# A change to a kernel

A Trainium2 kernel in raw Bass for eight cores. Each change is traced through the code before it is run; then its result is given, and at the end why.

## The inputs

From the reference program:

~~~python
kernel_name = 'mk_adaln_d1_jaxref_r8_c58ec4'
~~~

The reference program's inputs, by name, type and shape, before any split over the cores:

~~~text
L0_attn_x: float32 [8, 512, 128]
L0_attn_wq: float32 [1024, 128]
L0_attn_wk: float32 [1024, 128]
L0_attn_wv: float32 [1024, 128]
L0_attn_wo: float32 [128, 1024]
L0_ffn_g_shared: float32 [128]
L0_ffn_W1_s: float32 [2, 128, 512]
L0_ffn_b1_s: float32 [2, 512]
L0_ffn_W2_s: float32 [2, 512, 128]
L0_ffn_b2_s: float32 [2, 128]
L0_ffn_g_routed: float32 [128]
L0_ffn_W1_r: float32 [8, 128, 512]
L0_ffn_b1_r: float32 [8, 512]
L0_ffn_W2_r: float32 [8, 512, 128]
L0_ffn_b2_r: float32 [8, 128]
L0_ffn_centroids: float32 [128, 8]
L0_c: float32 [8, 128]
L0_wmod: float32 [128, 768]
~~~

## The kernel

This version passes the check below. Parts that the changes do not touch are left out, as marked.

~~~python
from contextlib import ExitStack
import concourse.bass as bass
from concourse import mybir
F32 = mybir.dt.float32
F32R = mybir.dt.float32r
ACT = mybir.ActivationFunctionType
ALU = mybir.AluOpType
AX = mybir.AxisListType
CORES = 8
P = 128
SEQ, C = 512, 128
CHUNKS, DH = 16, 64
PAIRS = CHUNKS // 2
GT = SEQ // CHUNKS
NPOS = GT * CHUNKS
GROUPS = SEQ // GT
QUADS, GQ = SEQ // P, P // GT
IT = NPOS // P
KQ = GQ * IT
TILES = QUADS * KQ
E_S, E_R, HID = 2, 8, 512
E = E_S + E_R
HT = HID // P
TOPK = 2
EPS_LN = 1e-5
EPS_RMS = float(2.0 ** -23)
EULER = 2.718281828459045
RING_S, RING_T, RING_P = 3, 2, 6
RING_H, RING_G, RING_Y, RING_W = 2, 4, 3, 2
EARLY = 6
T_LAG = 5
QK_AT, V_AT, Y_AT = (0, 4, 8, 12), (3, 7, 11, 15), (12, 13, 14, 15)
PV_AT = (12, 13, 13, 14, 16, 16, 17, 17)
O_AT = 18
TAIL, LAST_TAIL = 32, 77
LAST = 97
HALF_SEQ = SEQ // 2
E_HALVED = E_S + 1
UNITS = ([(e, h, t, HALF_SEQ) for t in (0, HALF_SEQ) for e in range(E_HALVED) for h in range(HT)]
         + [(e, h, 0, SEQ) for e in range(E_HALVED, E) for h in range(HT)])
NU, NA = len(UNITS), E_HALVED * HT
MOD_AT, MOD_STEP, SPLIT_AT, WARM = 3, 2, 14, 20
A_AT = (67, 74, 75) + tuple(range(77, 97))
ROUTE_STEP = 13
W2_LAG, SEL, Y_LAG, END = 4, -3, 5, 9
GATES_AT = NA + 9
SUMS = 1 + E_R
LOW = 32
def end_of(s):
    return NA + (E_S + s) * HT - 1
def sum_of(e):
    return max(0, e - E_S + 1)
def chain(eng, sem):
    seen = [0]
    def link(ins):
        seen[0] += 1
        ins.then_inc(sem, 1)
        eng.wait_ge(sem, seen[0])
    return link
def program(nc, dram):
    with ExitStack() as ctx:
        sem = lambda name: ctx.enter_context(nc.semaphore(name))
        sb = lambda name, shape, dt=F32: ctx.enter_context(nc.sbuf_tensor("t_" + name, shape, dt))
        psum = lambda name: ctx.enter_context(nc.psum_tensor(name, [P, 512], F32))
        ident, lower = sb("ident", [P, P]), sb("lower", [P, E_R, E_R])
        x, hT = sb("x", [P, QUADS, C]), sb("hT", [P, QUADS, P])
        mod = sb("mod", [P, 4, C])
        modT = sb("modT", [P, 3])
        unH, unL = sb("unH", [P, SEQ], F32R), sb("unL", [P, SEQ], F32R)
        wq, wk, wv, wo = (sb(name, [P, CHUNKS * DH]) for name in ("wq", "wk", "wv", "wo"))
# ... lines 71 to 76 left out
        wmod = raw[:].rearrange("p r k n -> p (r k n)")[:, 0:6 * C]
        stats, mv, rstd = sb("stats", [P, 6]), sb("mv", [P, QUADS, 2]), sb("rstd", [P, QUADS])
        sign, signT = sb("sign", [P, 2, C]), sb("signT", [P, 1])
        Q, KH, KL = (sb(name, [P, 2, GQ, NPOS], F32R) for name in ("Q", "KH", "KL"))
        V = sb("V", [P, 2, GQ, IT, DH])
        prob = sb("prob", [P, RING_P, NPOS])
        PT = sb("PT", [P, GQ, IT, NPOS])
        O = sb("O", [P, PAIRS, P])
# ... lines 85 to 87 left out
        euler, minus_half = sb("euler", [P, E_R]), sb("minus_half", [P, 1])
# ... lines 89 to 92 left out
        GH, GL = KH[:, 0], KL[:, 0]
        part, acc = PT[:, 1, 0:3, :], PT[:, 1, 3, :]
        w_late = {"w1H": Q[:, 0], "w1L": Q[:, 1], "w2H": KH[:, 1], "w2L": KL[:, 1]}
        def weights(name, e):
            return w_early[name][:, e, :] if e < EARLY else w_late[name][:, e - EARLY, :]
        bank_s = [psum("bank_s%d" % i) for i in range(RING_S)]
        bank_t = [psum("bank_t%d" % i) for i in range(RING_T)]
        bank_o, bank_qkv, bank_yu = psum("bank_o"), psum("bank_qkv"), psum("bank_yu")
        VW = IT * DH
        ps_y, ps_u = bank_yu[:, 0:C], bank_yu[:, C:2 * C]
        first_qk = (bank_qkv, bank_s[0], bank_s[1], bank_s[2])
        first_v = (bank_yu, bank_t[1], bank_t[0], bank_o)
        ps_mod, ps_modT, ps_z = bank_yu, bank_t[1][:, VW:VW + 3], (bank_o, bank_t[0], bank_t[0], bank_t[0])
        bank_h, bank_y = (bank_s[0], bank_s[1]), (bank_t[0], bank_t[1], bank_o)
        bank_g, bank_x, bank_back = (bank_qkv, bank_s[2]), bank_yu, (bank_yu, bank_s[0])
        c_loaded, small_loaded = sem("c_loaded"), sem("small_loaded")
        wmod_loaded = [sem("wmod_loaded%d" % i) for i in range(2)]
        x_loaded = [sem("x_loaded%d" % q) for q in range(QUADS)]
        wk_loaded = [sem("wk_loaded%d" % i) for i in range(2)]
        wq_loaded, wv_loaded, wo_loaded = sem("wq_loaded"), sem("wv_loaded"), sem("wo_loaded")
        expert_loaded = [sem("expert_loaded%d" % i) for i in range(RING_W)]
        const_ready, exp_c, silu_ready, modT_done, modT_ready, mod_done, mod_out, wq_ready, wo_ready = map(sem, (
            "const_ready", "exp_c", "silu_ready", "modT_done", "modT_ready", "mod_done", "mod_out", "wq_ready",
            "wo_ready"))
        mv_ready, rstd_ready, z_ready, zT_done, h_ready = map(sem, (
            "mv_ready", "rstd_ready", "z_ready", "zT_done", "h_ready"))
        qk_done, part_hi, part_lo, k_copied, v_done, v_ready = map(sem, (
            "qk_done", "part_hi", "part_lo", "k_copied", "v_done", "v_ready"))
        s_done, max_done, exp_done, rden_done, p_scaled, t_done, t_out, pv_done, o_dve, o_act, y_done = map(sem, (
            "s_done", "max_done", "exp_done", "rden_done", "p_scaled", "t_done", "t_out", "pv_done", "o_dve", "o_act",
            "y_done"))
        x_new, mv2_ready, rstd2_ready, u_ready, ms_ready, rr_ready, un_ready, x_out = map(sem, (
            "x_new", "mv2_ready", "rstd2_ready", "u_ready", "ms_ready", "rr_ready", "un_ready", "x_out"))
        unT_done, un_hi, un_lo, logit_done, logit_out, score_exp, cent_ready = map(sem, (
# ... lines 127 to 133 left out
        HALF = (slice(0, DH), slice(DH, P))
        def wait(eng, s, count):
            if count > 0:
                eng.wait_ge(s, count)
        def by_group(rows, bank):
            return bank[rows, :].rearrange("p (c g t) -> p c g t", c=4, g=GQ)
        def into_groups(buf, rows, par, half, odd):
            v = buf[rows, par, :, :].rearrange("p g (c o t) -> p o c g t", o=2, t=GT)
            return v[:, odd, 4 * half:4 * half + 4]
        def o_half(m, p, odd):
            slot = (2 * p + m) % GQ
            return (O[HALF[odd], :, slot * GT:(slot + 1) * GT],
                    bank_o[HALF[m], :].rearrange("p (c o t) -> p o c t", o=2, t=GT)[:, odd])
        def qk_bank(quad, f):
            return first_qk[f] if quad == 0 else bank_qkv
        def v_bank(quad, slot):
            return (first_v[slot] if quad == 0 else bank_qkv)[:, 0:VW]
        def tail_quad(k, offset):
            if k == LAST_TAIL + offset:
                return QUADS - 1
            q, r = divmod(k - TAIL - offset, KQ)
            return q if r == 0 and 0 <= q < QUADS - 1 else None
        def units_at(k):
            return [A_AT.index(k)] if k in A_AT else []
        def g_buffer(u):
            return prob[:, (TILES + u % RING_G) % RING_P, 0:UNITS[u][3]]
        LATE_UNITS = range(len(A_AT), NU + END)
        def pe_qk(pe, quad, f):
            w, half = (wk, wq)[f // 2], f % 2
            if quad == 0:
                pe.wait_ge(*((wk_loaded[f], 16) if f < 2 else (wq_ready, 1)))
            else:
                pe.wait_ge(v_ready, GQ * quad + f)
            pe.wait_ge(h_ready, quad + 1)
            for c in range(4):
                pair = 4 * half + c
                mm = pe.matmul(qk_bank(quad, f)[:, c * P:(c + 1) * P], w[:, pair * P:(pair + 1) * P], hT[:, quad, :],
                               start=True, stop=True)
            mm.then_inc(qk_done, 1)
        def pe_v(pe, quad, slot):
            if quad == 0 and slot == 0:
                pe.wait_ge(wv_loaded, 16)
            if quad == 0 and slot == 2:
                pe.wait_ge(h_ready, QUADS)
            if quad:
                pe.wait_ge(part_lo, 2 * (4 * quad + slot) + 2)
            rows = wv[:].rearrange("p (a c d) -> p c a d", c=4, d=DH)
            for c in range(4):
                mm = pe.matmul(v_bank(quad, slot)[c * GT:(c + 1) * GT, :], hT[:, quad, slot * GT:(slot + 1) * GT],
                               rows[:, c], start=True, stop=True, tile_position=(0, c * GT))
            mm.then_inc(v_done, 1)
        def pe_slot(pe, k):
            if k < TILES:
                quad, kq = divmod(k, KQ)
                par, slot, i = quad % 2, kq // IT, k % IT
                if kq == 0:
                    pe.wait_ge(part_lo, 8 * (quad + 1))
                    pe.wait_ge(k_copied, 64 * (quad + 1))
                wait(pe, exp_done, k - RING_S + 1)
                for part in (KH, KL):
                    mm = pe.matmul(bank_s[k % RING_S][:], Q[:, par, slot, i * P:(i + 1) * P], part[:, par, slot, :],
                                   start=(part is KH), stop=(part is KL))
                mm.then_inc(s_done, 1)
                if quad + 1 < QUADS and kq in V_AT:
                    pe_v(pe, quad + 1, V_AT.index(kq))
            kt = k - T_LAG
            if 0 <= kt < TILES:
                pe.wait_ge(p_scaled, kt + 1)
                wait(pe, t_out, kt - RING_T + 1)
                for a in range(IT):
                    mm = pe.transpose(bank_t[kt % RING_T][:, a * P:(a + 1) * P],
                                      prob[:, kt % RING_P, a * P:(a + 1) * P], ident[:])
                mm.then_inc(t_done, 1)
            for j, at in enumerate(PV_AT):
                p, r = divmod(k - at, 8)
                if r == 0 and 0 <= p < GROUPS // 2:
                    pe_pv(pe, p, j)
            quad, kq = divmod(k, KQ)
            if quad + 1 < QUADS and kq in QK_AT:
                pe_qk(pe, quad + 1, QK_AT.index(kq))
            quad, kq = k // KQ - 1, k % KQ
            if kq in Y_AT and 0 <= quad < QUADS:
                if kq == Y_AT[0]:
                    pe.wait_ge(o_dve, 4 * (quad + 1))
                    pe.wait_ge(o_act, 4 * (quad + 1))
                    wait(pe, logit_out, quad)
                    pe.wait_ge(wo_ready, 2)
                done = 2 * Y_AT.index(kq)
                for c in range(done, done + 2) if quad < QUADS - 1 else range(PAIRS) if done == 0 else ():
                    mm = pe.matmul(ps_y, O[:, c, :], wo[:, c * C:(c + 1) * C], start=(c == 0), stop=(c == PAIRS - 1),
                                   skip_group_check=True)
                if kq == Y_AT[-1 if quad < QUADS - 1 else 0]:
                    mm.then_inc(y_done, 1)
            quad = tail_quad(k, 6)
            if quad is not None:
                pe.wait_ge(un_ready, quad + 1)
                wait(pe, logit_out, quad)
                pe.transpose(ps_u, unq[:], ident[:]).then_inc(unT_done, 1)
            quad = tail_quad(k, 9)
            if quad is not None:
                if quad == 0:
                    pe.wait_ge(cent_ready, 1)
                pe.wait_ge(un_lo, quad + 1)
                cols = slice(quad * P, (quad + 1) * P)
                for n, (un, ce) in enumerate(((unH, centH), (unL, centH), (unH, centL))):
                    mm = pe.matmul(ps_u[:, 0:E_R], un[:, cols], ce[:], start=(n == 0), stop=(n == 2),
                                   skip_group_check=True)
                mm.then_inc(logit_done, 1)
            for u in units_at(k):
                pe_unit(pe, u)
# ... lines 244 to 258 left out
        def pe_unit(pe, u):
            if u < NU:
# ... lines 261 to 273 left out
                if u == GATES_AT:
                    pe.wait_ge(gate_ready, QUADS)
                    for q in range(QUADS):
                        mm = pe.transpose(bank_x[0:E_R, q * P:(q + 1) * P], gate[:, q, :], ident[:])
                    mm.then_inc(gT_done, 1)
            for s in range(1, SUMS):
                if u == end_of(s) - SEL:
# ... lines 281 to 283 left out
                    wait(pe, gate_out, s - 2)
                    pe.matmul(bank_g[s % 2][:], sel[:, s - 1, :], gT[:], start=True, stop=True).then_inc(gate_done, 1)
            v = u - W2_LAG
            if 0 <= v < NU:
# ... lines 288 to 301 left out
                for n_pass, (w, g) in enumerate((("w2H", GH), ("w2H", GL), ("w2L", GH))):
                    mm = pe.matmul(bank_y[s % RING_Y][:, t0:t0 + n], weights(w, e)[:, h * P:(h + 1) * P],
                                   g[:, v % RING_G, 0:n], start=bool(first and n_pass == 0),
                                   stop=bool(closes and n_pass == 2), skip_group_check=True)
                mm.then_inc(w2_done, 1)
        def back_at(q):
            return bank_back[q // 2][:, q % 2 * P:(q % 2 + 1) * P]
        def pe_back(pe):
# ... lines 310 to 317 left out
            for q in range(QUADS):
                mm = pe.matmul(back_at(q), last[:, q * P:(q + 1) * P], ident[:], start=False, stop=True,
                               is_transpose=True, skip_group_check=True)
                if q % 2:
                    mm.then_inc(back_done, 1)
        def act_qk(act, quad, f):
            for odd in range(2):
                act.wait_ge(qk_done, 4 * quad + f + 1)
                act.activation(into_groups((KH, Q)[f // 2], HALF[0], quad % 2, f % 2, odd),
                               by_group(HALF[odd], qk_bank(quad, f)), ACT.Copy).then_inc(part_hi, 1)
        def act_slot(act, k):
            if k < TILES:
                act.wait_ge(max_done, k + 1)
                wait(act, t_done, k - RING_P + 1)
                r = k % RING_P
                act.activation(prob[:, r, :], bank_s[k % RING_S][:], ACT.Exp, bias=nmax[:, r:r + 1],
                               accum_out=den[:, r:r + 1]).then_inc(exp_done, 1)
                quad, kq = divmod(k, KQ)
                if quad + 1 < QUADS and kq in QK_AT:
                    act_qk(act, quad + 1, QK_AT.index(kq))
            kt = k - T_LAG
            if 0 <= kt < TILES:
                g, i = divmod(kt, IT)
                act.wait_ge(t_done, kt + 1)
                if i == 0:
                    wait(act, pv_done, g // 2 - 1)
                act.activation(PT[:, g % GQ, :, i * P:(i + 1) * P],
                               bank_t[kt % RING_T][:].rearrange("p (a q) -> p a q", a=IT), ACT.Copy).then_inc(t_out, 1)
            p, r = divmod(k - O_AT, 8)
            if r == 0 and 0 <= p < GROUPS // 2:
                act.wait_ge(pv_done, p + 1)
                wait(act, y_done, p // 2)
                for odd in range(2):
                    o, sums = o_half(1, p, odd)
                    act.activation(o, sums, ACT.Copy).then_inc(o_act, 1)
            quad = tail_quad(k, 3)
            if quad is not None:
                act.wait_ge(u_ready, quad + 1)
                act.activation(sq[:], uq[:], ACT.Square, accum_out=ms[:]).then_inc(ms_ready, 1)
            quad = tail_quad(k, 7)
            if quad is not None:
                act.wait_ge(unT_done, quad + 1)
                act.activation(unH[:, quad * P:(quad + 1) * P], ps_u, ACT.Copy).then_inc(un_hi, 1)
            if k == TILES + 1:
                act.preload_act_table_set("gelu_and_others")
            for u in units_at(k):
                act_unit(act, u)
        def act_unit(act, u):
# ... lines 366 to 375 left out
            if 0 <= v < NU:
# ... lines 377 to 380 left out
                act.wait_ge(g_ready, v + 1)
                act.activation(GH[:, v % RING_G, 0:n], g_buffer(v), ACT.Copy).then_inc(g_hi, 1)
            if u == GATES_AT + 1:
                act.wait_ge(gT_done, 1)
                act.wait_ge(gT_zero, 1)
                act.activation(gT[0:E_R, :], bank_x[0:E_R, :], ACT.Copy).then_inc(gT_hi, 1)
        def dve_qk(dve, quad, f, odd):
            dve.wait_ge(part_hi, 2 * (4 * quad + f) + odd + 1)
            hi, lo = ((KH, KL), (Q, Q))[f // 2]
            dve.tensor_tensor(into_groups(lo, HALF[f // 2], quad % 2, f % 2, odd), by_group(HALF[odd], qk_bank(quad, f)),
                              into_groups(hi, HALF[0], quad % 2, f % 2, odd), ALU.subtract).then_inc(part_lo, 1)
        def dve_v(dve, quad, slot):
            dve.wait_ge(v_done, GQ * quad + slot + 1)
            wait(dve, pv_done, 2 * (quad - 2) + slot // 2 + 1)
            dve.tensor_copy(V[:, quad % 2, slot, :, :], v_bank(quad, slot).rearrange("p (a d) -> p a d", d=DH)
                            ).then_inc(v_ready, 1)
        def dve_slot(dve, link, k):
            if k < TILES:
                r = k % RING_P
                dve.wait_ge(s_done, k + 1)
                dve.tensor_reduce(nmax[:, r:r + 1], bank_s[k % RING_S][:], AX.X, ALU.max, negate=True
                                  ).then_inc(max_done, 1)
            if 1 <= k <= TILES:
                r = (k - 1) % RING_P
                dve.wait_ge(exp_done, k)
                dve.reciprocal(rden[:, r:r + 1], den[:, r:r + 1]).then_inc(rden_done, 1)
            quad, kq = divmod(k - 1, KQ)
            if 1 <= quad + 1 < QUADS and kq in QK_AT:
                for odd in range(2):
                    dve_qk(dve, quad + 1, QK_AT.index(kq), odd)
            quad, kq = divmod(k, KQ)
            if quad + 1 < QUADS and kq in V_AT:
                dve_v(dve, quad + 1, V_AT.index(kq))
            p, r = divmod(k - O_AT, 8)
            if r == 0 and 0 <= p < GROUPS // 2:
                dve.wait_ge(pv_done, p + 1)
                wait(dve, y_done, p // 2)
                for odd in range(2):
                    o, sums = o_half(0, p, odd)
                    dve.tensor_copy(o, sums).then_inc(o_dve, 1)
            dve_tail(dve, link, k)
            for u in units_at(k):
                dve_unit(dve, u)
        def dve_mod(dve, link, step):
# ... lines 425 to 440 left out
            if step in (6, 7):
                if step == 6:
                    dve.wait_ge(wo_loaded, 16)
                w = wo[:].rearrange("p (a c) -> p a c", c=C)[:, (step - 6) * PAIRS // 2:(step - 5) * PAIRS // 2]
                dve.tensor_tensor(w, w, mod[:, 0, :].unsqueeze(1).to_broadcast([P, PAIRS // 2, C]), ALU.mult
                                  ).then_inc(wo_ready, 1)
        def dve_tail(dve, link, k):
            quad = tail_quad(k, 0)
            if quad is not None:
                dve.wait_ge(y_done, quad + 1)
                wait(dve, x_out, quad)
                dve.tensor_tensor(xq[:], ps_y, x[:, quad, :], ALU.add).then_inc(x_new, 1)
                dve.wait_ge(x_new, quad + 1)
                link(dve.bn_stats(stats[:], xq[:]))
                dve.bn_aggr(mv2[:], stats[:]).then_inc(mv2_ready, 1)
            quad = tail_quad(k, 2)
            if quad is not None:
                dve.wait_ge(rstd2_ready, quad + 1)
                link(dve.tensor_scalar(uq[:], xq[:], mv2[:, 0:1], rstd2[:], ALU.subtract, ALU.mult))
                link(dve.tensor_tensor(uq[:], uq[:], mod[:, 2, :], ALU.mult))
                dve.tensor_tensor(uq[:], uq[:], mod[:, 1, :], ALU.add).then_inc(u_ready, 1)
            quad = tail_quad(k, 5)
            if quad is not None:
# ... lines 464 to 527 left out
        def split_step(pool, i):
# ... lines 529 to 542 left out
            if step == 4:
                pool.tensor_tensor(weights("w2L", e), w2, weights("w2H", e), ALU.subtract).then_inc(w_split, 1)
        pool_links = []
        def split_link(ins):
            pool_links[0](ins)
        def pool_slot(pool, k):
# ... lines 549 to 555 left out
            if quad is not None:
                pool.wait_ge(mv2_ready, quad + 1)
                pool_links[0](pool.tensor_scalar(rstd2[:], mv2[:, 1:2], EPS_LN, 1.0, ALU.add, ALU.mult))
                pool.tensor_tensor(rstd2[:], rstd2[:], minus_half[:], ALU.pow).then_inc(rstd2_ready, 1)
            quad = tail_quad(k, 4)
            if quad is not None:
                pool.wait_ge(ms_ready, quad + 1)
                pool_links[0](pool.tensor_scalar(rr[:], ms[:], C * EPS_RMS, 1.0, ALU.add, ALU.mult))
                pool.tensor_tensor(rr[:], rr[:], minus_half[:], ALU.pow).then_inc(rr_ready, 1)
                pool_links[0](pool.tensor_tensor(gu[:], uq[:], mod[:, 3, :], ALU.mult))
                pool.tensor_tensor(x[:, quad, :], xq[:], gu[:], ALU.add).then_inc(x_out, 1)
            quad = tail_quad(k, 11)
            if quad is not None:
                pool.wait_ge(logit_out, quad + 1)
                pool.tensor_tensor(score[:, quad, :], euler[:], neg_logit[:, quad, :], ALU.pow).then_inc(score_exp, 1)
            if k in SPLIT_SLOTS:
                split_step(pool, SPLIT_SLOTS.index(k))
        SPLIT_SLOTS = list(range(LAST))[SPLIT_AT::2][:5 * EARLY]
        def load_expert(eng, e):
            w1, w2, i = ("w1s", "w2s", e) if e < E_S else ("w1r", "w2r", e - E_S)
            done = expert_loaded[e % RING_W]
            eng.dma_start(raw[:, e % RING_W, 0, :], dram[w1][i]).then_inc(done, 16)
            eng.dma_start(raw[:, e % RING_W, 1, :].rearrange("p (h c) -> p h c", h=HT),
                          dram[w2][i].rearrange("(h p) c -> p h c", p=P)).then_inc(done, 16)
        def copy_keys(sp, quad):
            for half in range(2):
                for buf, ready in ((KH, part_hi), (KL, part_lo)):
                    sp.wait_ge(ready, 2 * (4 * quad + half) + 2)
                    cols = slice(8 * half * GT, 8 * (half + 1) * GT)
                    sp.dma_start(buf[HALF[1], quad % 2, :, cols].bitcast(F32),
                                 buf[HALF[0], quad % 2, :, cols].bitcast(F32)).then_inc(k_copied, 16)
        block = ctx.enter_context(nc.Block())
        @block.sync
        def _(sp):
            xr = dram["x"].rearrange("(q p) c -> p q c", p=P)
            sp.dma_start(x[:, 0, :], xr[:, 0, :]).then_inc(x_loaded[0], 16)
            sp.dma_start(wmod[:, 0:2 * C], dram["wmod"][:, 0:2 * C]).then_inc(wmod_loaded[0], 16)
            for i in range(2):
                cols = slice(i * 4 * P, (i + 1) * 4 * P)
                sp.dma_start(wk[:, cols], dram["wkT"][:, cols]).then_inc(wk_loaded[i], 16)
            sp.dma_start(wq[:], dram["wqT"]).then_inc(wq_loaded, 16)
            sp.dma_start(wv[:], dram["wvT"]).then_inc(wv_loaded, 16)
            sp.dma_start(wmod[:, 2 * C:], dram["wmod"][:, 2 * C:]).then_inc(wmod_loaded[1], 16)
            for name, t in (("cent", cent), ("g2", g2), ("b1", b1), ("b2T", b2T)):
                sp.dma_start(t[:], dram[name]).then_inc(small_loaded, 16)
            sp.dma_start(wo[:], dram["woT"]).then_inc(wo_loaded, 16)
            copy_keys(sp, 0)
            sp.wait_ge(mod_done, 2)
            for e in range(RING_W):
                load_expert(sp, e)
            nxt = RING_W
            for quad in range(1, QUADS):
                copy_keys(sp, quad)
                if quad == QUADS - 2:
                    sp.wait_ge(w_split, 2 * (nxt - RING_W + 1))
                    load_expert(sp, nxt)
                    nxt += 1
            for e in range(nxt, E):
                sp.wait_ge(w_split, 2 * (e - RING_W + 1))
                load_expert(sp, e)
            out = dram["out"].rearrange("(q p) c -> p q c", p=P)
            for i in range(2):
                half = slice(i * QUADS // 2, (i + 1) * QUADS // 2)
                sp.wait_ge(res_ready, i + 1)
                sp.dma_start(out[:, half, :], x[:, half, :]).then_inc(stored, 16)
            sp.wait_ge(stored, 32)
        @block.tensor
        def _(pe):
            pe.wait_ge(const_ready, 1)
            for i in range(WARM):
                pe.transpose(bank_s[0][:, 0:P], ident[:], ident[:])
            pe.wait_ge(wmod_loaded[0], 16)
            pe.wait_ge(z_ready, 1)
            pe.transpose(ps_z[0][:, 0:P], hT[:, 0, :], ident[:]).then_inc(zT_done, 1)
            pe.wait_ge(silu_ready, 1)
            for k in range(2):
                mm = pe.matmul(ps_modT[:, k:k + 1], wmod[:, k * C:(k + 1) * C], sc[:], start=True, stop=True)
            mm.then_inc(modT_done, 1)
            for f in range(4):
                pe_qk(pe, 0, f)
                if f == 1:
                    for q in range(1, QUADS):
                        pe.wait_ge(z_ready, q + 1)
                        mm = pe.transpose(ps_z[q][:, q * P:(q + 1) * P], hT[:, q, :], ident[:])
                    mm.then_inc(zT_done, 1)
            for slot in range(GQ):
                pe_v(pe, 0, slot)
            for k in range(LAST):
                pe_slot(pe, k)
                if k == MOD_AT:
                    pe.wait_ge(wmod_loaded[1], 16)
                    pe.wait_ge(silu_ready, 2)
                    pe.wait_ge(v_ready, 1)
                    pe.matmul(ps_mod[:], scB[:], wmod[:, 2 * C:6 * C], start=True, stop=True).then_inc(mod_done, 1)
                if k == MOD_AT + MOD_STEP:
                    pe.wait_ge(mod_out, 1)
                    pe.matmul(ps_mod[:, 0:1], wmod[:, 5 * C:6 * C], sc[:], start=True, stop=True).then_inc(mod_done, 1)
            for u in LATE_UNITS:
                pe_unit(pe, u)
            pe_back(pe)
        @block.scalar
        def _(act):
            act.preload_act_table_set("exp_and_others")
            act.dma_start(cT[:], dram["cT"]).then_inc(c_loaded, 16)
            xr = dram["x"].rearrange("(q p) c -> p q c", p=P)
            for q in range(1, QUADS):
                act.dma_start(x[:, q, :], xr[:, q, :]).then_inc(x_loaded[q], 16)
            act.wait_ge(c_loaded, 16)
            act.activation(ec[:], cT[:], ACT.Exp, scale=-1.0).then_inc(exp_c, 1)
            act.wait_ge(modT_ready, 1)
            for q in range(QUADS):
                act.wait_ge(zT_done, min(q, 1) + 1)
                act.activation(hT[:, q, :], ps_z[q][:, q * P:(q + 1) * P], ACT.Identity, scale=modT[:, 1:2],
                               bias=modT[:, 0:1]).then_inc(h_ready, 1)
                if q == 0:
                    for f in range(2):
                        act_qk(act, 0, f)
            for f in range(2, 4):
                act_qk(act, 0, f)
            for k in range(LAST):
                act_slot(act, k)
                if k == MOD_AT:
                    act.wait_ge(mod_done, 1)
                    act.activation(mod[:].rearrange("p k c -> p (k c)"), ps_mod[:], ACT.Copy).then_inc(mod_out, 1)
                if k == MOD_AT + MOD_STEP:
                    act.wait_ge(mod_done, 2)
                    act.activation(modT[:, 2:3], ps_mod[:, 0:1], ACT.Copy).then_inc(mod_out, 1)
            for u in LATE_UNITS:
                act_unit(act, u)
        @block.vector
        def _(dve):
            link = chain(dve, dve_chain)
            def statistics(q):
                dve.wait_ge(x_loaded[q], 16)
                wait(dve, mv_ready, q)
                link(dve.bn_stats(stats[:], x[:, q, :]))
                dve.bn_aggr(mv[:, q, :], stats[:]).then_inc(mv_ready, 1)
            def normalized(q):
                dve.wait_ge(mv_ready, q + 1)
                dve.wait_ge(rstd_ready, q + 1)
                dve.tensor_scalar(hT[:, q, :], x[:, q, :], mv[:, q, 0:1], rstd[:, q:q + 1], ALU.subtract, ALU.mult
                                  ).then_inc(z_ready, 1)
            statistics(0)
            dve.wait_ge(exp_c, 1)
            link(dve.tensor_scalar(ec[:], ec[:], 1.0, None, ALU.add))
            link(dve.reciprocal(ec[:], ec[:]))
            dve.tensor_tensor(sc[:], ec[:], cT[:], ALU.mult).then_inc(silu_ready, 1)
            normalized(0)
            dve.wait_ge(modT_done, 1)
            dve.tensor_copy(modT[:, 0:1], ps_modT[:, 0:1])
            dve.tensor_scalar(modT[:, 1:2], ps_modT[:, 1:2], 1.0, None, ALU.add).then_inc(modT_ready, 1)
            for q in range(1, QUADS):
                statistics(q)
            dve.wait_ge(silu_ready, 1)
            dve.tensor_copy(scB[:], sc[:].to_broadcast([P, P])).then_inc(silu_ready, 1)
            for q in range(1, QUADS):
                normalized(q)
            for f in range(4):
                for odd in range(2):
                    dve_qk(dve, 0, f, odd)
            for slot in range(GQ):
                dve_v(dve, 0, slot)
            for k in range(LAST):
                dve_slot(dve, link, k)
                if 0 <= k - MOD_AT - MOD_STEP - 1 < 8:
                    dve_mod(dve, link, k - MOD_AT - MOD_STEP - 1)
                if k == MOD_AT + 12:
                    dve.wait_ge(small_loaded, 64)
                    link(dve.tensor_copy(centH[:], cent[:]))
                    dve.tensor_tensor(centL[:], cent[:], centH[:], ALU.subtract).then_inc(cent_ready, 1)
                    dve.tensor_tensor(b2s[:], b2T[:, 0:1], b2T[:, 1:2], ALU.add)
                    dve.wait_ge(const_ready, 1)
                    dve.tensor_scalar(gT[:].rearrange("p (q c) -> p q c", q=QUADS),
                                      ident[:].unsqueeze(1).to_broadcast([P, QUADS, P]), 0.0, None, ALU.mult
                                      ).then_inc(gT_zero, 1)
                    dve.tensor_tensor(sel[:], ident[:, 0:E_R].unsqueeze(2).to_broadcast([P, E_R, P]),
                                      ident[:, LOW:LOW + E_R].unsqueeze(2).to_broadcast([P, E_R, P]), ALU.add
                                      ).then_inc(sel_ready, 1)
            for u in LATE_UNITS:
                dve_unit(dve, u)
            for i in range(2):
                half = slice(i * QUADS // 2, (i + 1) * QUADS // 2)
                dve.wait_ge(back_done, i + 1)
                dve.tensor_tensor(x[:, half, :], bank_back[i][:, 0:HALF_SEQ].rearrange(
                    "p (q c) -> p q c", c=C), x[:, half, :], ALU.add).then_inc(res_ready, 1)
        @block.gpsimd
        def _(pool):
            link = chain(pool, pool_chain)
            pool_links.append(link)
            link(pool.memset(ident[:], 0.0))
            pool.affine_select(out=ident[:], in_=ident[:], compare_op=ALU.not_equal, fill=1.0, base=0,
                               pattern=[[-1, P]], channel_multiplier=1).then_inc(const_ready, 1)
            link(pool.memset(minus_half[:], -0.5))
            for q in range(QUADS):
                pool.wait_ge(mv_ready, q + 1)
                link(pool.tensor_scalar(rstd[:, q:q + 1], mv[:, q, 1:2], EPS_LN, 1.0, ALU.add, ALU.mult))
                pool.tensor_tensor(rstd[:, q:q + 1], rstd[:, q:q + 1], minus_half[:], ALU.pow).then_inc(rstd_ready, 1)
            pool.wait_ge(wq_loaded, 16)
            pool.tensor_scalar(wq[:], wq[:], float(DH) ** -0.5, 1.0, ALU.mult, ALU.mult).then_inc(wq_ready, 1)
            link(pool.memset(lower[:], 1.0))
            pool.affine_select(out=lower[:], in_=lower[:], compare_op=ALU.is_gt, fill=0.0, base=0,
                               pattern=[[1, E_R], [-1, E_R]], channel_multiplier=0)
            pool.memset(euler[:], EULER)
            for k in range(LAST):
                pool_slot(pool, k)
            for i in range(5 * EARLY, 5 * E):
                split_step(pool, i)
            for s in range(1, SUMS - 1):
                pool.wait_ge(y_gated, s + 1)
                wait(pool, acc_done, s - 1)
                first = part[:, 0, :] if s == 1 else acc
                pool.tensor_tensor(acc, first, part[:, s % 3, :], ALU.add).then_inc(acc_done, 1)
def kernel(L0_attn_x, L0_attn_wq, L0_attn_wk, L0_attn_wv, L0_attn_wo, L0_ffn_g_shared, L0_ffn_W1_s, L0_ffn_b1_s,
           L0_ffn_W2_s, L0_ffn_b2_s, L0_ffn_g_routed, L0_ffn_W1_r, L0_ffn_b1_r, L0_ffn_W2_r, L0_ffn_b2_r,
# ... lines 770 to 788 left out
    dram = {k[:-5]: nc.dram_tensor(k, v.shape, F32, kind="ExternalInput").ap() for k, v in maps[0].items()}
    dram["out"] = nc.dram_tensor("out_dram", (SEQ, C), F32, kind="ExternalOutput").ap()
# ... lines 791 to 794 left out
~~~

## The check

Each version is built for the chip and then run in the instruction-level simulator with its race detector on. The run must end, and the outputs must be finite and agree with the reference within bounds. A version can fail by a data race, a semaphore race, a deadlock, NaN or inf, wrong values, a read of memory that it has not written, or a refusal by the build. The simulator fills memory that was never written with NaN and refuses most reads of bytes that still belong to an earlier tile.

## Change 1, to the kernel above

~~~diff
--- before.py
+++ after.py
@@ -30,6 +30,7 @@
 EARLY = 6
 T_LAG = 5
 QK_AT, V_AT, Y_AT = (0, 4, 8, 12), (3, 7, 11, 15), (12, 13, 14, 15)
+FIRST_V_AT = 1
 PV_AT = (12, 13, 13, 14, 16, 16, 17, 17)
 O_AT = 18
 TAIL, LAST_TAIL = 32, 77
@@ -100,24 +101,26 @@
         bank_o, bank_qkv, bank_yu = psum("bank_o"), psum("bank_qkv"), psum("bank_yu")
         VW = IT * DH
         ps_y, ps_u = bank_yu[:, 0:C], bank_yu[:, C:2 * C]
-        first_qk = (bank_qkv, bank_s[0], bank_s[1], bank_s[2])
-        first_v = (bank_yu, bank_t[1], bank_t[0], bank_o)
-        ps_mod, ps_modT, ps_z = bank_yu, bank_t[1][:, VW:VW + 3], (bank_o, bank_t[0], bank_t[0], bank_t[0])
+        first_k = (bank_s[0], bank_t[0], bank_t[1], bank_qkv)
+        first_q = (bank_yu, bank_s[2])
+        first_v = (bank_o[:, 0:VW], bank_o[:, VW:2 * VW], bank_t[1][:, 0:VW], bank_t[1][:, VW:2 * VW])
+        ps_mod, ps_modT, ps_z = bank_yu, bank_s[1][:, 0:2], bank_o
         bank_h, bank_y = (bank_s[0], bank_s[1]), (bank_t[0], bank_t[1], bank_o)
         bank_g, bank_x, bank_back = (bank_qkv, bank_s[2]), bank_yu, (bank_yu, bank_s[0])
         c_loaded, small_loaded = sem("c_loaded"), sem("small_loaded")
         wmod_loaded = [sem("wmod_loaded%d" % i) for i in range(2)]
-        x_loaded = [sem("x_loaded%d" % q) for q in range(QUADS)]
+        x_loaded = [sem("x_loaded%d" % i) for i in range(2)]
         wk_loaded = [sem("wk_loaded%d" % i) for i in range(2)]
-        wq_loaded, wv_loaded, wo_loaded = sem("wq_loaded"), sem("wv_loaded"), sem("wo_loaded")
+        wq_loaded = [sem("wq_loaded%d" % i) for i in range(2)]
+        wv_loaded, wo_loaded = sem("wv_loaded"), sem("wo_loaded")
         expert_loaded = [sem("expert_loaded%d" % i) for i in range(RING_W)]
         const_ready, exp_c, silu_ready, modT_done, modT_ready, mod_done, mod_out, wq_ready, wo_ready = map(sem, (
             "const_ready", "exp_c", "silu_ready", "modT_done", "modT_ready", "mod_done", "mod_out", "wq_ready",
             "wo_ready"))
         mv_ready, rstd_ready, z_ready, zT_done, h_ready = map(sem, (
             "mv_ready", "rstd_ready", "z_ready", "zT_done", "h_ready"))
-        qk_done, part_hi, part_lo, k_copied, v_done, v_ready = map(sem, (
-            "qk_done", "part_hi", "part_lo", "k_copied", "v_done", "v_ready"))
+        first_k_done, qk_done, part_hi, part_lo, k_copied, v_done, v_ready = map(sem, (
+            "first_k_done", "qk_done", "part_hi", "part_lo", "k_copied", "v_done", "v_ready"))
         s_done, max_done, exp_done, rden_done, p_scaled, t_done, t_out, pv_done, o_dve, o_act, y_done = map(sem, (
             "s_done", "max_done", "exp_done", "rden_done", "p_scaled", "t_done", "t_out", "pv_done", "o_dve", "o_act",
             "y_done"))
@@ -145,9 +148,9 @@
             return (O[HALF[odd], :, slot * GT:(slot + 1) * GT],
                     bank_o[HALF[m], :].rearrange("p (c o t) -> p o c t", o=2, t=GT)[:, odd])
         def qk_bank(quad, f):
-            return first_qk[f] if quad == 0 else bank_qkv
+            return first_q[f - 2] if quad == 0 else bank_qkv
         def v_bank(quad, slot):
-            return (first_v[slot] if quad == 0 else bank_qkv)[:, 0:VW]
+            return first_v[slot] if quad == 0 else bank_qkv[:, 0:VW]
         def tail_quad(k, offset):
             if k == LAST_TAIL + offset:
                 return QUADS - 1
@@ -158,11 +161,22 @@
         def g_buffer(u):
             return prob[:, (TILES + u % RING_G) % RING_P, 0:UNITS[u][3]]
         LATE_UNITS = range(len(A_AT), NU + END)
+        def pe_first_k(pe, n):
+            half, odd = divmod(n, 2)
+            if odd == 0:
+                pe.wait_ge(wk_loaded[half], 16)
+            pe.wait_ge(h_ready, 1)
+            for c in range(4):
+                chunk = 2 * (4 * half + c) + odd
+                for m in range(2):
+                    mm = pe.matmul(first_k[n][HALF[m], c * P:(c + 1) * P], wk[:, chunk * DH:(chunk + 1) * DH],
+                                   hT[:, 0, :], start=True, stop=True, tile_position=(0, m * DH))
+            mm.then_inc(first_k_done, 1)
         def pe_qk(pe, quad, f):
             w, half = (wk, wq)[f // 2], f % 2
             if quad == 0:
-                pe.wait_ge(*((wk_loaded[f], 16) if f < 2 else (wq_ready, 1)))
-            else:
+                pe.wait_ge(wq_ready, half + 1)
+            elif quad > 1 or f:
                 pe.wait_ge(v_ready, GQ * quad + f)
             pe.wait_ge(h_ready, quad + 1)
             for c in range(4):
@@ -173,7 +187,6 @@
         def pe_v(pe, quad, slot):
             if quad == 0 and slot == 0:
                 pe.wait_ge(wv_loaded, 16)
-            if quad == 0 and slot == 2:
                 pe.wait_ge(h_ready, QUADS)
             if quad:
                 pe.wait_ge(part_lo, 2 * (4 * quad + slot) + 2)
@@ -186,14 +199,21 @@
             if k < TILES:
                 quad, kq = divmod(k, KQ)
                 par, slot, i = quad % 2, kq // IT, k % IT
-                if kq == 0:
+                if k == 0:
+                    pe.wait_ge(part_lo, 6)
+                if k == 2:
+                    pe.wait_ge(part_lo, 8)
+                if quad and kq == 0:
                     pe.wait_ge(part_lo, 8 * (quad + 1))
-                    pe.wait_ge(k_copied, 64 * (quad + 1))
+                    pe.wait_ge(k_copied, 64 * quad)
                 wait(pe, exp_done, k - RING_S + 1)
                 for part in (KH, KL):
                     mm = pe.matmul(bank_s[k % RING_S][:], Q[:, par, slot, i * P:(i + 1) * P], part[:, par, slot, :],
                                    start=(part is KH), stop=(part is KL))
                 mm.then_inc(s_done, 1)
+                if k == FIRST_V_AT:
+                    for v in range(GQ):
+                        pe_v(pe, 0, v)
                 if quad + 1 < QUADS and kq in V_AT:
                     pe_v(pe, quad + 1, V_AT.index(kq))
             kt = k - T_LAG
@@ -322,9 +342,13 @@
                     mm.then_inc(back_done, 1)
         def act_qk(act, quad, f):
             for odd in range(2):
-                act.wait_ge(qk_done, 4 * quad + f + 1)
+                act.wait_ge(qk_done, 4 * quad + f - 1)
                 act.activation(into_groups((KH, Q)[f // 2], HALF[0], quad % 2, f % 2, odd),
                                by_group(HALF[odd], qk_bank(quad, f)), ACT.Copy).then_inc(part_hi, 1)
+        def act_first_k(act, n):
+            act.wait_ge(first_k_done, n + 1)
+            act.activation(into_groups(KH, slice(0, P), 0, *divmod(n, 2)), by_group(slice(0, P), first_k[n]), ACT.Copy
+                           ).then_inc(part_hi, 1)
         def act_slot(act, k):
             if k < TILES:
                 act.wait_ge(max_done, k + 1)
@@ -389,6 +413,10 @@
             hi, lo = ((KH, KL), (Q, Q))[f // 2]
             dve.tensor_tensor(into_groups(lo, HALF[f // 2], quad % 2, f % 2, odd), by_group(HALF[odd], qk_bank(quad, f)),
                               into_groups(hi, HALF[0], quad % 2, f % 2, odd), ALU.subtract).then_inc(part_lo, 1)
+        def dve_first_k(dve, n):
+            dve.wait_ge(part_hi, n + 1)
+            dve.tensor_tensor(into_groups(KL, slice(0, P), 0, *divmod(n, 2)), by_group(slice(0, P), first_k[n]),
+                              into_groups(KH, slice(0, P), 0, *divmod(n, 2)), ALU.subtract).then_inc(part_lo, 1)
         def dve_v(dve, quad, slot):
             dve.wait_ge(v_done, GQ * quad + slot + 1)
             wait(dve, pv_done, 2 * (quad - 2) + slot // 2 + 1)
@@ -409,6 +437,9 @@
                 for odd in range(2):
                     dve_qk(dve, quad + 1, QK_AT.index(kq), odd)
             quad, kq = divmod(k, KQ)
+            if k == FIRST_V_AT:
+                for v in range(GQ):
+                    dve_v(dve, 0, v)
             if quad + 1 < QUADS and kq in V_AT:
                 dve_v(dve, quad + 1, V_AT.index(kq))
             p, r = divmod(k - O_AT, 8)
@@ -589,17 +620,18 @@
         def _(sp):
             xr = dram["x"].rearrange("(q p) c -> p q c", p=P)
             sp.dma_start(x[:, 0, :], xr[:, 0, :]).then_inc(x_loaded[0], 16)
-            sp.dma_start(wmod[:, 0:2 * C], dram["wmod"][:, 0:2 * C]).then_inc(wmod_loaded[0], 16)
             for i in range(2):
                 cols = slice(i * 4 * P, (i + 1) * 4 * P)
                 sp.dma_start(wk[:, cols], dram["wkT"][:, cols]).then_inc(wk_loaded[i], 16)
-            sp.dma_start(wq[:], dram["wqT"]).then_inc(wq_loaded, 16)
+            sp.dma_start(x[:, 1:QUADS, :], xr[:, 1:QUADS, :]).then_inc(x_loaded[1], 16)
+            for i in range(2):
+                cols = slice(i * 4 * P, (i + 1) * 4 * P)
+                sp.dma_start(wq[:, cols], dram["wqT"][:, cols]).then_inc(wq_loaded[i], 16)
             sp.dma_start(wv[:], dram["wvT"]).then_inc(wv_loaded, 16)
             sp.dma_start(wmod[:, 2 * C:], dram["wmod"][:, 2 * C:]).then_inc(wmod_loaded[1], 16)
             for name, t in (("cent", cent), ("g2", g2), ("b1", b1), ("b2T", b2T)):
                 sp.dma_start(t[:], dram[name]).then_inc(small_loaded, 16)
             sp.dma_start(wo[:], dram["woT"]).then_inc(wo_loaded, 16)
-            copy_keys(sp, 0)
             sp.wait_ge(mod_done, 2)
             for e in range(RING_W):
                 load_expert(sp, e)
@@ -626,20 +658,19 @@
                 pe.transpose(bank_s[0][:, 0:P], ident[:], ident[:])
             pe.wait_ge(wmod_loaded[0], 16)
             pe.wait_ge(z_ready, 1)
-            pe.transpose(ps_z[0][:, 0:P], hT[:, 0, :], ident[:]).then_inc(zT_done, 1)
+            pe.transpose(ps_z[:, 0:P], hT[:, 0, :], ident[:]).then_inc(zT_done, 1)
             pe.wait_ge(silu_ready, 1)
             for k in range(2):
                 mm = pe.matmul(ps_modT[:, k:k + 1], wmod[:, k * C:(k + 1) * C], sc[:], start=True, stop=True)
             mm.then_inc(modT_done, 1)
-            for f in range(4):
+            for n in range(4):
+                pe_first_k(pe, n)
+            for f in range(2, 4):
                 pe_qk(pe, 0, f)
-                if f == 1:
-                    for q in range(1, QUADS):
-                        pe.wait_ge(z_ready, q + 1)
-                        mm = pe.transpose(ps_z[q][:, q * P:(q + 1) * P], hT[:, q, :], ident[:])
-                    mm.then_inc(zT_done, 1)
-            for slot in range(GQ):
-                pe_v(pe, 0, slot)
+            pe.wait_ge(z_ready, QUADS)
+            for q in range(1, QUADS):
+                mm = pe.transpose(ps_z[:, q * P:(q + 1) * P], hT[:, q, :], ident[:])
+            mm.then_inc(zT_done, 1)
             for k in range(LAST):
                 pe_slot(pe, k)
                 if k == MOD_AT:
@@ -657,21 +688,19 @@
         def _(act):
             act.preload_act_table_set("exp_and_others")
             act.dma_start(cT[:], dram["cT"]).then_inc(c_loaded, 16)
-            xr = dram["x"].rearrange("(q p) c -> p q c", p=P)
-            for q in range(1, QUADS):
-                act.dma_start(x[:, q, :], xr[:, q, :]).then_inc(x_loaded[q], 16)
+            act.dma_start(wmod[:, 0:2 * C], dram["wmod"][:, 0:2 * C]).then_inc(wmod_loaded[0], 16)
             act.wait_ge(c_loaded, 16)
             act.activation(ec[:], cT[:], ACT.Exp, scale=-1.0).then_inc(exp_c, 1)
             act.wait_ge(modT_ready, 1)
             for q in range(QUADS):
                 act.wait_ge(zT_done, min(q, 1) + 1)
-                act.activation(hT[:, q, :], ps_z[q][:, q * P:(q + 1) * P], ACT.Identity, scale=modT[:, 1:2],
+                act.activation(hT[:, q, :], ps_z[:, q * P:(q + 1) * P], ACT.Identity, scale=modT[:, 1:2],
                                bias=modT[:, 0:1]).then_inc(h_ready, 1)
                 if q == 0:
-                    for f in range(2):
-                        act_qk(act, 0, f)
-            for f in range(2, 4):
-                act_qk(act, 0, f)
+                    for n in range(4):
+                        act_first_k(act, n)
+                    act_qk(act, 0, 2)
+            act_qk(act, 0, 3)
             for k in range(LAST):
                 act_slot(act, k)
                 if k == MOD_AT:
@@ -686,21 +715,18 @@
         def _(dve):
             link = chain(dve, dve_chain)
             def statistics(q):
-                dve.wait_ge(x_loaded[q], 16)
+                dve.wait_ge(x_loaded[min(q, 1)], 16)
                 wait(dve, mv_ready, q)
                 link(dve.bn_stats(stats[:], x[:, q, :]))
                 dve.bn_aggr(mv[:, q, :], stats[:]).then_inc(mv_ready, 1)
-            def normalized(q):
-                dve.wait_ge(mv_ready, q + 1)
-                dve.wait_ge(rstd_ready, q + 1)
-                dve.tensor_scalar(hT[:, q, :], x[:, q, :], mv[:, q, 0:1], rstd[:, q:q + 1], ALU.subtract, ALU.mult
-                                  ).then_inc(z_ready, 1)
             statistics(0)
             dve.wait_ge(exp_c, 1)
             link(dve.tensor_scalar(ec[:], ec[:], 1.0, None, ALU.add))
             link(dve.reciprocal(ec[:], ec[:]))
             dve.tensor_tensor(sc[:], ec[:], cT[:], ALU.mult).then_inc(silu_ready, 1)
-            normalized(0)
+            dve.wait_ge(rstd_ready, 1)
+            dve.tensor_scalar(hT[:, 0, :], x[:, 0, :], mv[:, 0, 0:1], rstd[:, 0:1], ALU.subtract, ALU.mult
+                              ).then_inc(z_ready, 1)
             dve.wait_ge(modT_done, 1)
             dve.tensor_copy(modT[:, 0:1], ps_modT[:, 0:1])
             dve.tensor_scalar(modT[:, 1:2], ps_modT[:, 1:2], 1.0, None, ALU.add).then_inc(modT_ready, 1)
@@ -708,13 +734,11 @@
                 statistics(q)
             dve.wait_ge(silu_ready, 1)
             dve.tensor_copy(scB[:], sc[:].to_broadcast([P, P])).then_inc(silu_ready, 1)
-            for q in range(1, QUADS):
-                normalized(q)
-            for f in range(4):
+            for n in range(4):
+                dve_first_k(dve, n)
+            for f in range(2, 4):
                 for odd in range(2):
                     dve_qk(dve, 0, f, odd)
-            for slot in range(GQ):
-                dve_v(dve, 0, slot)
             for k in range(LAST):
                 dve_slot(dve, link, k)
                 if 0 <= k - MOD_AT - MOD_STEP - 1 < 8:
@@ -746,12 +770,20 @@
             pool.affine_select(out=ident[:], in_=ident[:], compare_op=ALU.not_equal, fill=1.0, base=0,
                                pattern=[[-1, P]], channel_multiplier=1).then_inc(const_ready, 1)
             link(pool.memset(minus_half[:], -0.5))
-            for q in range(QUADS):
-                pool.wait_ge(mv_ready, q + 1)
-                link(pool.tensor_scalar(rstd[:, q:q + 1], mv[:, q, 1:2], EPS_LN, 1.0, ALU.add, ALU.mult))
-                pool.tensor_tensor(rstd[:, q:q + 1], rstd[:, q:q + 1], minus_half[:], ALU.pow).then_inc(rstd_ready, 1)
-            pool.wait_ge(wq_loaded, 16)
-            pool.tensor_scalar(wq[:], wq[:], float(DH) ** -0.5, 1.0, ALU.mult, ALU.mult).then_inc(wq_ready, 1)
+            for first, last in ((0, 1), (1, QUADS)):
+                pool.wait_ge(mv_ready, last)
+                link(pool.tensor_scalar(rstd[:, first:last], mv[:, first:last, 1], EPS_LN, 1.0, ALU.add, ALU.mult))
+                pool.tensor_tensor(rstd[:, first:last], rstd[:, first:last],
+                                   minus_half[:].to_broadcast([P, last - first]), ALU.pow).then_inc(rstd_ready, 1)
+            pool.wait_ge(rstd_ready, 2)
+            for q in range(1, QUADS):
+                pool.tensor_scalar(hT[:, q, :], x[:, q, :], mv[:, q, 0:1], rstd[:, q:q + 1], ALU.subtract, ALU.mult
+                                   ).then_inc(z_ready, 1)
+            for i in range(2):
+                cols = slice(i * 4 * P, (i + 1) * 4 * P)
+                pool.wait_ge(wq_loaded[i], 16)
+                pool.tensor_scalar(wq[:, cols], wq[:, cols], float(DH) ** -0.5, 1.0, ALU.mult, ALU.mult
+                                   ).then_inc(wq_ready, 1)
             link(pool.memset(lower[:], 1.0))
             pool.affine_select(out=lower[:], in_=lower[:], compare_op=ALU.is_gt, fill=0.0, base=0,
                                pattern=[[1, E_R], [-1, E_R]], channel_multiplier=0)
~~~

### Trace

**Step 1. The hunks in order.**
- New constant `FIRST_V_AT = 1`.
- PSUM map: `first_k` = s0, t0, t1, qkv. `first_q` = yu, s2. `first_v` = two halves of `bank_o` and two halves of `bank_t[1]`. `ps_modT` moves to s1, `ps_z` to `bank_o`.
- Semaphores: `x_loaded` has two, `wq_loaded` has two, `first_k_done` is new.
- `pe_first_k`, `act_first_k`, `dve_first_k` form K of quad 0 on all 128 partitions. `copy_keys(sp, 0)` goes.
- `pe_qk`, `act_qk` and `pe_slot` waits are recounted.
- V of quad 0 moves from the prologue into k = 1 on PE and DVE.
- DMAs move between SP and ACT. z for quads 1 to 3 moves from DVE to Pool, and the wq scaling is split.

**Step 2. Does the new K have the same layout?** `chunk = 2 * (4 * half + c) + odd`. For n = 0, c = 0..3 this gives chunks 0, 2, 4, 6; for n = 3 it gives 9, 11, 13, 15. The old code used pair 4*half + c and rows `HALF[odd]`, which is the same chunk. Each output is 64 partitions by 128 columns, at column tile 0 or 64, matching `tile_position=(0, m * DH)`. Both halves of KH and KL receive the same key, which the removed DMA used to supply. The layout agrees.

**Step 3. Counts of the recounted semaphores.** `qk_done` now gets 2 in quad 0. `act_qk` waits for 4*quad + f - 1: 1 and 2 for quad 0, 3 for quad 1 f = 0, and 14 for quad 3 f = 3, while the total is 2 + 12 = 14. `part_hi` gets 4 from K and 4 from Q, so 8 as before; `dve_qk(0, 2, 0)` waits for 5. `k_copied` gains 64 per quad from quad 1 on, and PE waits for `64 * quad`: 64, 128, 192. All can be met.

**Step 4. Is Q ready at k = 0 with `part_lo` at 6?** Six means four K pieces plus Q half 0, both odd values. Half 0 fills columns 0..255, which are i = 0 and 1, so k = 0 and 1. At k = 2, columns 256..383 are needed, and `pe.wait_ge(part_lo, 8)` covers them.

**Step 5. Can the prologue lock up, or can `z_ready` be met by the wrong engine?** DVE gives the first increment, Pool the other three. Pool needs `mv_ready` at 4. DVE runs `statistics(1)` only after `dve.wait_ge(modT_done, 1)`, and PE reaches that increment after its own `z_ready` wait of 1. Pool's increments therefore cannot meet the first wait. Pool forms z before scaling wq; PE waits for wq in `pe_qk(0, 2)`, and for z only after the `pe_qk` calls. ACT waits for `zT_done` at 2 only after `act_qk(0, 2)`, which needs nothing later from PE. DVE passes f = 3 once ACT has made h and read that bank. There is no cycle.

**Step 6. Pool's new operands and waits.** `mv[:, first:last, 1]` is [P, 1], then [P, 3]; the broadcast exponent matches. All are in SBUF. The multiply is linked before the power, and `pool.wait_ge(rstd_ready, 2)` stands before the scalar reads. The Trainium skill's GPSIMD page says consecutive Pool instructions are no barrier between cores; these waits supply one. The dropped `mv_ready` wait on DVE is covered through `rstd_ready`, since Pool saw that mv first.

**Step 7. Banks reused in the prologue.** z0 goes to `bank_o`, and ACT reads it before `h_ready` 1. PE has waited for that in `pe_first_k` before z1..z3 enter `bank_o`. Those three transposes give one increment after the last, so ACT does not read among them. `ps_modT` in s1 is read by DVE long before S tile 1. At k = 0, `pe_qk(1, 0)` has lost its `v_ready` wait and writes `bank_qkv`, which was `first_k[3]`; its last reader gave `part_lo` 4, and PE has waited for 6. At k = 2, s2 is free at `part_lo` 8. At k = 3, `bank_yu` is free for the same reason. No conflict here.

**Step 8. V of quad 0 at k = 1.** VW = 4 * 64 = 256. Slot 0 is `bank_o[:, 0:256]` and slot 1 is `bank_o[:, 256:512]`. These are different bytes of one 2 KiB bank. Slots 2 and 3 share `bank_t[1]` likewise. Before the first write, `h_ready` 4 frees `bank_o`, and `part_lo` 6 frees `bank_t[1]` from `first_k[2]`. Old tenants are clear.

Does anything keep DVE out of `bank_o` while slot 1 is being written? PE runs:

`for v in range(GQ): pe_v(pe, 0, v)`

For slot 0 it waits for `wv_loaded` and `h_ready`. For slots 1, 2 and 3 with quad 0 there is no wait: `if quad:` skips the `part_lo` one. Each slot ends with `mm.then_inc(v_done, 1)`. DVE runs `dve_v(dve, 0, v)` with `dve.wait_ge(v_done, GQ * quad + slot + 1)`, which is 1 for slot 0. The `pv_done` count is negative and skipped.

By hand: PE finishes slot 0 and `v_done` = 1. PE goes straight on to four matmuls into `bank_o[32c:32c+32, 256:512]`, c = 0..3, all four quadrants. DVE, released by `v_done` = 1, copies `bank_o[:, 0:256]`, all 128 partitions. The only edge is from slot 0's writes to the read; none joins the read to slot 1's writes. The same happens with slot 2's read, released at 3, against slot 3's writes into `bank_t[1]`.

**Step 9. Could another wait hide the overlap?** Before `dve_v`, DVE at k = 1 waits for `s_done` 2, `exp_done` 1 and `part_hi` 9 and 10. PE gives `s_done` 2 before V; the other two come from ACT at k = 0, off `max_done` 1 and `qk_done` 3, which PE also gives before V. None depends on `v_done` 2. DVE may be ready before slot 0 ends, or come later in the run of 16 fp32 matmuls. The Trainium skill's PSUM page says two engines on one bank and quadrant collide even at disjoint columns, a TensorE write against a VectorE read included. The column split is no protection.

Elsewhere the visible code keeps to this. `act_qk` and `dve_qk` overlap only on opposite `HALF` rows, and `pe_back` signals only at odd q, after both halves of a bank are written. The old `first_v` had four separate banks. The new pairing breaks the separation.

**Step 10. Later reuse.** `bank_t[1]` is next written at k = 6 under `p_scaled` 2. Pool's scaling lines are left out, so its wait for `rden_done` is not shown. `pe_pv` and parts of the tail are also left out. The finding does not rest on them.

**Step 11. Weighing.** Counts, layout and progress hold in the printed lines. The fault is the unordered pair on `bank_o` at k = 1, slot 1 write against slot 0 read, repeated on `bank_t[1]`. The bytes are disjoint, so values might survive in a lenient model, but the check counts a bank conflict as a race. The forecast is a data race of the PSUM bank kind, first met when DVE copies V slot 0.

Verdict before the run: it fails with a data race (chance of passing: 10 in 100).

### Result

The version failed with a data race.

~~~text
PsumBankConflict: PSUM bank conflict (core 0): DVE READ(bank_o) and the earlier PE WRITE(bank_o) both use PSUM bank 5, partitions 0-31, and nothing orders them: the earlier instruction is PE instruction #79 and engine DVE is only synchronized with PE instructions through #78.
Prior Instruction I-222 :  PE Matmult out=[dt.float32@bank_o_set+256:[[512, 32], [1, 256]]] in=[dt.float32@t_wv_set:[[1024, 128], [256, 4], [1, 64]], dt.float32@t_hT_set+32:[[512, 128], [1, 32]]] start_tensor_calc=True stop_tensor_calc=True tile_size=(128, 32) tile_position=(0, 0) 
Current Instruction I-2496 : DVE TensorCopy wait:S[v_done]>=1 out=[dt.float32@t_V_set:[[2048, 128], [1, 256]]] in=[dt.float32@bank_o_set:[[512, 128], [1, 256]]]  update:S[v_ready]++1
~~~

## Trying a fix

Step 8 found this fault. DVE `TensorCopy`, released by `v_done` >= 1, reads `bank_o` columns 0 to 255, while PE #79 writes from column 256 and DVE is synchronized only through #78. A repair must order each pair's second write before its first read, in `bank_t[1]` as well.

~~~diff
--- before.py
+++ after.py
@@ -419,5 +419,5 @@
                               into_groups(KH, slice(0, P), 0, *divmod(n, 2)), ALU.subtract).then_inc(part_lo, 1)
         def dve_v(dve, quad, slot):
-            dve.wait_ge(v_done, GQ * quad + slot + 1)
+            dve.wait_ge(v_done, GQ * quad + (slot if quad else slot | 1) + 1)
             wait(dve, pv_done, 2 * (quad - 2) + slot // 2 + 1)
             dve.tensor_copy(V[:, quad % 2, slot, :, :], v_bank(quad, slot).rearrange("p (a d) -> p a d", d=DH)
~~~

For quad 0 the counts become 2, 2, 4, 4, so both halves of `bank_o`, then of `bank_t[1]`, are written before DVE reads either. PE issues all four slots without waiting for `v_ready`, so no cycle arises; later quads keep their counts. The remaining risk is reuse: `bank_t[1]` at k = 6 and `bank_o` at k = 12 likely follow DVE through `p_scaled`, whose left-out producer is not printed. Another hidden fault is possible, but none shows in the printed lines. Chance of passing: 88 in 100.

The patched version passed the check.

The run confirms that counts 2, 2, 4, 4 remove the reported conflict in the simulator; the patched version was not run on a chip. The patch cures the fault. It gives up the overlap of slot 0's copy with slot 1's matmuls, and of slot 2's with slot 3's. The try says that a repair must put each pair's second write before its first read; that is one way. Making PE wait for `v_ready` 1 before slot 1 and 3 before slot 3 would also order the accesses, and four separate banks would remove the shared bank. The forecast's chain through `p_scaled` is a guess at left-out lines, but the reuse does not depend on it. At k = 4 `pe_qk(pe, 1, 1)` waits for `v_ready` 5, and DVE gives the fifth increment only after all four copies of quad 0. PE passes that wait before it writes `bank_t[1]` at k = 6 or `bank_o` at k = 12.

## Why change 1 failed

The deciding rule is the one on the Trainium skill's PSUM page: two engines may not use one bank and quadrant at once, even at disjoint columns. Before the change the four entries of `first_v` were four separate banks, so PE could fill the next slot while DVE copied the last. On a chip, accesses that overlap would do harm: the page measures a TensorE write against a VectorE read as a collision, with status 1004 and mostly wrong read data.

The trace in hindsight. The forecast was right, by the right cause. Step 8 decided it, and step 9 rightly found that no other wait of DVE covers slot 1.

The hand counts of steps 3 and 9 hold: `qk_done` 14 in all, `part_hi` 8 after quad 0, and 16 matmuls over the four V slots.

The second pair, in `bank_t[1]`, is unnamed by the message but follows from the same lines; the patched version orders it with count 4. The pass supports, for the simulator, what steps 5 to 7 concluded about progress, Pool's waits and bank reuse. Step 10 left `pe_pv` and Pool's scaling lines open because they are left out; for the reuse of the two V banks, the `v_ready` 5 wait at k = 4 is enough.

To carry over. When a change packs two outputs into column halves of one PSUM bank, check every read of one half by another engine against the writes of the other half on the same quadrants. Either the reader waits for the last matmul of both halves, or the second half's matmuls wait for the first half's read to finish.
